# A change to a kernel

A Trainium2 kernel in Tile for eight cores. Each change is traced through the code before it is run; then its result is given, and at the end why.

## The inputs

From the reference program:

~~~python
kernel_name = 'mk_adaln_ffn_d1_seqx_r4_b4e9ee'
~~~

The reference program's inputs, by name, type and shape, before any split over the cores:

~~~text
x: bfloat16 [32, 64, 512]
cond_1024: bfloat16 [32, 256]
L0_cond_W3: bfloat16 [256, 512]
L0_cond_b3: bfloat16 [512]
L0_cond_W2: bfloat16 [512, 512]
L0_cond_b2: bfloat16 [512]
L0_ffn_W_fc: bfloat16 [2048, 512]
L0_ffn_W_proj: bfloat16 [512, 2048]
~~~

## The kernel

This version passes the check below.

~~~python
import concourse.bass as bass
import concourse.tile as tile
from concourse import mybir
from concourse.libnrt import PhysicalAddress, get_dma_mask_from_physical, logical_to_physical_core_id
from concourse.masks import make_identity
BF = mybir.dt.bfloat16
F32 = mybir.dt.float32
ALU = mybir.AluOpType
ACT = mybir.ActivationFunctionType
ENG = mybir.EngineType
ALL = ("core_a", "core_b", "hbm")
GROUPS = [list(range(8))]
PIECES = [(0, 0, 512), (1, 0, 256), (1, 256, 512)]
def chip_of(arm):
    me = arm.logical % 8
    phys = [logical_to_physical_core_id(arm.logical - me + r, arm.node_id_4, trn_type="TRN2") for r in range(8)]
    return me, [PhysicalAddress.from_phys(p) for p in phys]
def lowest(mask, n):
    got = 0
    while n:
        low = mask & -mask
        got, mask, n = got | low, mask ^ low, n - 1
    return got
def input_shard_spec():
    return {
        "x": (ALL, None, None),
        "cond_1024": (ALL, None),
        "L0_ffn_W_fc": (ALL, None),
        "L0_ffn_W_proj": (None, ALL),
    }
def kernel(tc, ins, outs):
    nc = tc.nc
    out = outs[0]
    x, cond = ins["x"], ins["cond_1024"]
    W3, b3, W2, b2 = (ins["L0_cond_" + k] for k in ("W3", "b3", "W2", "b2"))
    wfc, wpj = ins["L0_ffn_W_fc"], ins["L0_ffn_W_proj"]
    with tc.sbuf_pool(name="sb", bufs=1) as sb, tc.psum_pool(name="ps", bufs=8) as ps:
        mine = [sb.tile([128, 512], BF, name=f"mine{c}") for c in range(4)]
        every = [sb.tile([128, 8, 512], BF, name=f"every{c}") for c in range(4)]
        ot = [sb.tile([128, c1 - c0], BF, name=f"ot{i}") for i, (t, c0, c1) in enumerate(PIECES)]
        fin = [sb.tile([128, 8, c1 - c0], BF, name=f"fin{i}") for i, (t, c0, c1) in enumerate(PIECES)]
        wf = [sb.tile([128, 512], BF, name=f"wf{j}") for j in range(2)]
        wp = sb.tile([128, 4, 256], BF, name="wp")
        rows = sb.tile([16, 128], BF, name="rows")
        xt = sb.tile([128, 2, 512], BF, name="xt")
        W3t = sb.tile([128, 2, 512], BF, name="W3t")
        W2t = sb.tile([128, 4, 512], BF, name="W2t")
        ident = sb.tile([128, 128], BF, name="ident")
        make_identity(nc, ident[:])
        gmean = sb.tile([128, 128], BF, name="gmean")
        ones = sb.tile([128, 1], BF, name="ones")
        mix = sb.tile([128, 128], BF, name="mix")
        with tc.manual_schedule(engines={ENG.SP, ENG.Activation, ENG.DVE}):
            for j in range(2):
                nc.sync.dma_start(out=wf[j][:], in_=wfc[j * 128:(j + 1) * 128, :])
            nc.sync.dma_start(out=xt[:], in_=x.rearrange("b s d -> (b s) d").rearrange("(t p) d -> p t d", p=128))
            nc.scalar.dma_start(out=rows[0:8, :], in_=cond.rearrange("b (k p) -> (b k) p", p=128))
            nc.scalar.dma_start(out=rows[8:12, :], in_=b3.rearrange("(k p) -> k p", p=128))
            nc.scalar.dma_start(out=rows[12:16, :], in_=b2.rearrange("(k p) -> k p", p=128))
            nc.scalar.preload_act_table(ACT.Sqrt)
            nc.sync.dma_start(out=W3t[:], in_=W3.rearrange("(k p) d -> p k d", p=128))
            nc.sync.dma_start(out=W2t[:], in_=W2.rearrange("(k p) d -> p k d", p=128))
            nc.sync.dma_start(out=wp[:], in_=wpj.rearrange("(i p) h -> p i h", p=128))
            first = nc.sync.partition_id() == 0
            nc.vector.memset(gmean[:], 0.0)
            for a in range(2):
                nc.vector.memset(gmean[a * 64:(a + 1) * 64, a * 64:(a + 1) * 64], 1.0 / 128)
            nc.vector.memset(ones[:], 1.0)
            nc.vector.tensor_scalar(mix[:], ident[:], 64.0, None, op0=ALU.mult)
            for a in range(2):
                blk = mix[a * 64:(a + 1) * 64, a * 64:(a + 1) * 64]
                nc.vector.tensor_scalar(blk, blk, 1.0, None, op0=ALU.add)
        blocks = [[wf[j][:, k * 128:(k + 1) * 128] for k in range(4)] for j in range(2)]
        blocks += [[wp[:, i, k * 128:(k + 1) * 128] for i in range(4)] for k in range(2)]
        a2, sg, sc, m = ([sb.tile([128, 512], BF, name=f"{n}{c}") for c in range(4)] for n in ("a2", "sg", "sc", "m"))
        pt, pm = [None] * 4, [None] * 4
        def turn(c):
            pt[c] = ps.tile([128, 512], BF, name="pt", tag="work")
            for i, blk in enumerate(blocks[c]):
                nc.tensor.transpose(pt[c][:, i * 128:(i + 1) * 128], blk, ident[:])
            nc.scalar.activation(a2[c][:], pt[c][:], ACT.Abs, scale=2.0)
            nc.scalar.activation(sg[c][:], pt[c][:], ACT.Sign)
        def mean(c):
            pm[c] = ps.tile([128, 512], F32, name="pm", tag="work")
            nc.tensor.matmul(pm[c][:], lhsT=gmean[:], rhs=a2[c][:], start=True, stop=True)
        def ternary(c):
            nc.vector.tensor_scalar(sc[c][:], pm[c][:], 1e-8, None, op0=ALU.max)
            nc.vector.tensor_tensor(m[c][:], a2[c][:], sc[c][:], op=ALU.is_gt)
            nc.vector.tensor_tensor(m[c][:], m[c][:], sg[c][:], op=ALU.mult)
            nc.vector.tensor_tensor(mine[c][:], m[c][:], sc[c][:], op=ALU.mult)
        colT = sb.tile([128, 8], BF, name="colT")
        bias = sb.tile([128, 8], F32, name="bias")
        qe = sb.tile([128, 4, 4], F32, name="qe")
        xx = sb.tile([128, 4, 256], BF, name="xx")
        y = sb.tile([128, 4, 256], BF, name="y")
        h2 = sb.tile([128, 16, 256], BF, name="h2")
        sq = sb.tile([128, 16, 256], BF, name="sq")
        rs = sb.tile([128, 2], F32, name="rs")
        px, py = [None] * 4, [None] * 4
        with tc.collective(replica_groups=GROUPS, shared_outs=[e[:] for e in every + fin],
                           sems=4 + len(PIECES)) as cc:
            with tc.manual_schedule(engines={ENG.PE, ENG.Activation, ENG.DVE}):
                turn(0)
                mean(0)
                turn(1)
                ternary(0)
                mean(1)
                prow = ps.tile([128, 16], BF, name="prow", tag="work")
                nc.tensor.transpose(prow[:], rows[:], ident[0:16, 0:16])
                nc.vector.tensor_copy(colT[:], prow[:, 0:8])
                nc.vector.tensor_copy(bias[:], prow[:, 8:16])
                ternary(1)
                for dc in range(4):
                    px[dc] = ps.tile([128, 256], F32, name="px", tag="work")
                    for t in range(2):
                        nc.tensor.matmul(px[dc][:, t * 128:(t + 1) * 128], lhsT=xt[:, t, dc * 128:(dc + 1) * 128],
                                         rhs=mix[:], start=True, stop=True)
                pq = ps.tile([128, 4, 4], F32, name="pq", tag="work")
                cq = colT[:].rearrange("p (b k) -> p k b", k=2)
                for dc in range(4):
                    for k in range(2):
                        nc.tensor.matmul(pq[:, dc, :], lhsT=W3t[:, k, dc * 128:(dc + 1) * 128], rhs=cq[:, k, :],
                                         start=(k == 0), stop=(k == 1))
                    nc.scalar.activation(qe[:, dc, :], pq[:, dc, :], ACT.Relu, bias=bias[:, dc:dc + 1])
                    nc.vector.tensor_tensor(
                        xx[:, dc, :].rearrange("p (b s) -> p b s", s=64),
                        px[dc][:].rearrange("p (b s) -> p b s", s=64),
                        qe[:, dc, :].unsqueeze(2).to_broadcast([128, 4, 64]), op=ALU.mult)
                for dc in range(4):
                    for ec in range(4):
                        if dc == 0:
                            py[ec] = ps.tile([128, 256], F32, name="py", tag="work")
                        nc.tensor.matmul(py[ec][:], lhsT=W2t[:, dc, ec * 128:(ec + 1) * 128], rhs=xx[:, dc, :],
                                         start=(dc == 0), stop=(dc == 3))
                for ec in range(4):
                    nc.scalar.activation(y[:, ec, :], py[ec][:], ACT.Relu, bias=bias[:, 4 + ec:5 + ec])
                turn(2)
                mean(2)
                turn(3)
                ternary(2)
                mean(3)
                ternary(3)
                for c in range(4):
                    inc = cc.remote_dma_broadcast_einops(every[c][:], mine[c][:], remote_sem=cc.sems[c],
                                                         repeat="R p f -> S p R f")
                    cc.wait_inc(cc.sems[c], inc, acquire=[every[c][:]])
                for c in range(16):
                    ph = ps.tile([128, 256], F32, name="ph", tag="work")
                    for dk in range(4):
                        nc.tensor.matmul(ph[:], lhsT=every[c // 8][:, c % 8, dk * 128:(dk + 1) * 128], rhs=y[:, dk, :],
                                         start=(dk == 0), stop=(dk == 3))
                    r = sb.tile([128, 256], BF, name="r", tag="r", bufs=3)
                    nc.scalar.activation(r[:], ph[:], ACT.Relu)
                    nc.vector.tensor_tensor(h2[:, c, :], r[:], r[:], op=ALU.mult)
                    nc.vector.tensor_tensor(sq[:, c, :], h2[:, c, :], h2[:, c, :], op=ALU.mult)
                for i, (t, c0, c1) in enumerate(PIECES):
                    po = ps.tile([128, c1 - c0], F32, name="po", tag="work")
                    for c in range(16):
                        nc.tensor.matmul(po[:], lhsT=h2[:, c, t * 128:(t + 1) * 128],
                                         rhs=every[2 + c // 8][:, c % 8, c0:c1],
                                         start=(c == 0), stop=(c == 15))
                        if i == 0 and c == 12:
                            pss = ps.tile([128, 2], F32, name="pss", tag="work")
                            for u in range(2):
                                for e in range(16):
                                    nc.tensor.matmul(pss[:, u:u + 1], lhsT=sq[:, e, u * 128:(u + 1) * 128],
                                                     rhs=ones[:], start=(e == 0), stop=(e == 15))
                            nc.vector.tensor_scalar(rs[:], pss[:], 1.0 / 2048, 1.1920928955078125e-07,
                                                    op0=ALU.mult, op1=ALU.add)
                            nc.scalar.activation(rs[:], rs[:], ACT.Sqrt)
                            nc.vector.reciprocal(rs[:], rs[:])
                    nc.vector.scalar_tensor_tensor(out=ot[i][:], in0=po[:], scalar=rs[:, t:t + 1],
                                                   in1=xt[:, t, c0:c1], op0=ALU.mult, op1=ALU.add)
            ov = out.rearrange("b s d -> (b s) d").rearrange("(r t p) d -> p r t d", r=8, p=128)
            for i, (t, c0, c1) in enumerate(PIECES):
                for arm in tc.SwitchCoreId([ENG.Pool]):
                    me, cores = chip_of(arm)
                    if me:
                        cc.remote_dma(fin[i][:, me, :], ot[i][:], remote_sem=cc.sems[4 + i], pid=cores[0].pnc,
                                      routing_id=cores[0].rid,
                                      dma_engine_mask=lowest(get_dma_mask_from_physical(cores[me].phys, cores[0].phys), 8))
                    else:
                        cc.wait_inc(cc.sems[4 + i], 7 * 8, acquire=[fin[i][:]])
                nc.sync.dma_start(out=ov[:, 0, t, c0:c1], in_=ot[i][:])
                nc.sync.dma_start(out=ov[:, 1:, t, c0:c1], in_=fin[i][:, 1:, :], cond=first,
                                  bounds_check="skip_entire_dma")
~~~

## The check

Each version is built for the chip and then run in the instruction-level simulator with its race detector on. The run must end, and the outputs must be finite and agree with the reference within bounds. A version can fail by a data race, a semaphore race, a deadlock, NaN or inf, wrong values, a read of memory that it has not written, or a refusal by the build. The simulator fills memory that was never written with NaN and refuses most reads of bytes that still belong to an earlier tile. Tile gives a tile its slot at its first write; tiles of one tag take their slots in the order in which the code first writes them, while other ready work may be reordered; a deadlock over slots is found when the kernel is built. The race detector takes semaphore waits and drains, with what follows from them, as order. Queue order serves between TensorE's matmuls and transposes, except in the row-tile case below; on another engine it does not order a compute instruction's write after an earlier compute instruction's read, whatever the distance. It also counts as data races, when nothing orders them, two engines on one PSUM bank and 32-partition quadrant, reads included; two matmuls from different row tiles of one tiling mode into one bank and quadrant; and two Pool instructions in which different Q7 cores both read or both write the same 16 partitions, the cores being counted from each operand's start partition. A wait on an engine's compute instruction covers its earlier compute instructions. Most reads of SBUF or PSUM bytes last written under another tensor's name are refused, padding included.

## Change 1, to the kernel above

~~~diff
--- before.py
+++ after.py
@@ -10,7 +10,7 @@
 ENG = mybir.EngineType
 ALL = ("core_a", "core_b", "hbm")
 GROUPS = [list(range(8))]
-PIECES = [(0, 0, 512), (1, 0, 256), (1, 256, 512)]
+PIECES = [(0, 0, 512), (1, 0, 256), (1, 256, 384), (1, 384, 512)]
 def chip_of(arm):
     me = arm.logical % 8
     phys = [logical_to_physical_core_id(arm.logical - me + r, arm.node_id_4, trn_type="TRN2") for r in range(8)]
@@ -50,15 +50,16 @@
         gmean = sb.tile([128, 128], BF, name="gmean")
         ones = sb.tile([128, 1], BF, name="ones")
         mix = sb.tile([128, 128], BF, name="mix")
+        for dst, src in ((rows[0:8, :], cond.rearrange("b (k p) -> (b k) p", p=128)),
+                         (rows[8:12, :], b3.rearrange("(k p) -> k p", p=128)),
+                         (rows[12:16, :], b2.rearrange("(k p) -> k p", p=128))):
+            nc.gpsimd.dma_start(out=dst, in_=src)
         with tc.manual_schedule(engines={ENG.SP, ENG.Activation, ENG.DVE}):
-            for j in range(2):
-                nc.sync.dma_start(out=wf[j][:], in_=wfc[j * 128:(j + 1) * 128, :])
+            nc.scalar.preload_act_table(ACT.Sqrt)
+            nc.sync.dma_start(out=wf[0][:], in_=wfc[0:128, :])
             nc.sync.dma_start(out=xt[:], in_=x.rearrange("b s d -> (b s) d").rearrange("(t p) d -> p t d", p=128))
-            nc.scalar.dma_start(out=rows[0:8, :], in_=cond.rearrange("b (k p) -> (b k) p", p=128))
-            nc.scalar.dma_start(out=rows[8:12, :], in_=b3.rearrange("(k p) -> k p", p=128))
-            nc.scalar.dma_start(out=rows[12:16, :], in_=b2.rearrange("(k p) -> k p", p=128))
-            nc.scalar.preload_act_table(ACT.Sqrt)
             nc.sync.dma_start(out=W3t[:], in_=W3.rearrange("(k p) d -> p k d", p=128))
+            nc.sync.dma_start(out=wf[1][:], in_=wfc[128:256, :])
             nc.sync.dma_start(out=W2t[:], in_=W2.rearrange("(k p) d -> p k d", p=128))
             nc.sync.dma_start(out=wp[:], in_=wpj.rearrange("(i p) h -> p i h", p=128))
             first = nc.sync.partition_id() == 0
@@ -73,97 +74,141 @@
         blocks = [[wf[j][:, k * 128:(k + 1) * 128] for k in range(4)] for j in range(2)]
         blocks += [[wp[:, i, k * 128:(k + 1) * 128] for i in range(4)] for k in range(2)]
         a2, sg, sc, m = ([sb.tile([128, 512], BF, name=f"{n}{c}") for c in range(4)] for n in ("a2", "sg", "sc", "m"))
-        pt, pm = [None] * 4, [None] * 4
-        def turn(c):
-            pt[c] = ps.tile([128, 512], BF, name="pt", tag="work")
-            for i, blk in enumerate(blocks[c]):
-                nc.tensor.transpose(pt[c][:, i * 128:(i + 1) * 128], blk, ident[:])
-            nc.scalar.activation(a2[c][:], pt[c][:], ACT.Abs, scale=2.0)
-            nc.scalar.activation(sg[c][:], pt[c][:], ACT.Sign)
-        def mean(c):
-            pm[c] = ps.tile([128, 512], F32, name="pm", tag="work")
-            nc.tensor.matmul(pm[c][:], lhsT=gmean[:], rhs=a2[c][:], start=True, stop=True)
-        def ternary(c):
-            nc.vector.tensor_scalar(sc[c][:], pm[c][:], 1e-8, None, op0=ALU.max)
-            nc.vector.tensor_tensor(m[c][:], a2[c][:], sc[c][:], op=ALU.is_gt)
-            nc.vector.tensor_tensor(m[c][:], m[c][:], sg[c][:], op=ALU.mult)
-            nc.vector.tensor_tensor(mine[c][:], m[c][:], sc[c][:], op=ALU.mult)
         colT = sb.tile([128, 8], BF, name="colT")
         bias = sb.tile([128, 8], F32, name="bias")
         qe = sb.tile([128, 4, 4], F32, name="qe")
         xx = sb.tile([128, 4, 256], BF, name="xx")
         y = sb.tile([128, 4, 256], BF, name="y")
-        h2 = sb.tile([128, 16, 256], BF, name="h2")
-        sq = sb.tile([128, 16, 256], BF, name="sq")
+        r = [sb.tile([128, 256], BF, name=f"r{c}") for c in range(16)]
+        h2 = [sb.tile([128, 256], BF, name=f"h{c}") for c in range(16)]
+        sq = [sb.tile([128, 256], BF, name=f"sq{c}") for c in range(16)]
         rs = sb.tile([128, 2], F32, name="rs")
-        px, py = [None] * 4, [None] * 4
+        def bank(shape, dtype=F32):
+            return ps.tile(shape, dtype, name="bank", tag="bank")
+        pt, pm, px, py = [None] * 4, [None] * 4, [None] * 2, [None] * 4
+        pt[0], pm[0] = bank([128, 512], BF), bank([128, 512])
+        prow, pq = bank([128, 16], BF), bank([128, 4, 4])
+        pt[1], pm[1] = bank([128, 512], BF), bank([128, 512])
+        px = [bank([128, 2, 256]) for _ in range(2)]
+        def warm(p, n):
+            for _ in range(n):
+                nc.tensor.matmul(p[:, 0:128], lhsT=gmean[:], rhs=gmean[:], start=True, stop=True)
+        def turn(c):
+            for i, blk in enumerate(blocks[c]):
+                nc.tensor.transpose(pt[c][:, i * 128:(i + 1) * 128], blk, ident[:])
+        def absolute(c):
+            nc.scalar.activation(a2[c][:], pt[c][:], ACT.Abs, scale=2.0)
+        def sign(c):
+            nc.scalar.activation(sg[c][:], pt[c][:], ACT.Sign)
+        def mean(c):
+            nc.tensor.matmul(pm[c][:], lhsT=gmean[:], rhs=a2[c][:], start=True, stop=True)
+        def floor(c):
+            nc.vector.tensor_scalar(sc[c][:], pm[c][:], 1e-8, None, op0=ALU.max)
+        def ternary(c):
+            nc.vector.tensor_tensor(m[c][:], a2[c][:], sc[c][:], op=ALU.is_gt)
+            nc.vector.tensor_tensor(m[c][:], m[c][:], sg[c][:], op=ALU.mult)
+            nc.vector.tensor_tensor(mine[c][:], m[c][:], sc[c][:], op=ALU.mult)
         with tc.collective(replica_groups=GROUPS, shared_outs=[e[:] for e in every + fin],
                            sems=4 + len(PIECES)) as cc:
             with tc.manual_schedule(engines={ENG.PE, ENG.Activation, ENG.DVE}):
+                warm(pm[0], 17)
                 turn(0)
+                absolute(0)
+                sign(0)
+                warm(pm[0], 6)
+                for dc in range(4):
+                    for t in range(2):
+                        nc.tensor.matmul(px[dc // 2][:, dc % 2, t * 128:(t + 1) * 128],
+                                         lhsT=xt[:, t, dc * 128:(dc + 1) * 128], rhs=mix[:], start=True, stop=True)
                 mean(0)
-                turn(1)
-                ternary(0)
-                mean(1)
-                prow = ps.tile([128, 16], BF, name="prow", tag="work")
+                floor(0)
                 nc.tensor.transpose(prow[:], rows[:], ident[0:16, 0:16])
                 nc.vector.tensor_copy(colT[:], prow[:, 0:8])
                 nc.vector.tensor_copy(bias[:], prow[:, 8:16])
-                ternary(1)
-                for dc in range(4):
-                    px[dc] = ps.tile([128, 256], F32, name="px", tag="work")
-                    for t in range(2):
-                        nc.tensor.matmul(px[dc][:, t * 128:(t + 1) * 128], lhsT=xt[:, t, dc * 128:(dc + 1) * 128],
-                                         rhs=mix[:], start=True, stop=True)
-                pq = ps.tile([128, 4, 4], F32, name="pq", tag="work")
+                ternary(0)
+                turn(1)
+                absolute(1)
                 cq = colT[:].rearrange("p (b k) -> p k b", k=2)
                 for dc in range(4):
                     for k in range(2):
                         nc.tensor.matmul(pq[:, dc, :], lhsT=W3t[:, k, dc * 128:(dc + 1) * 128], rhs=cq[:, k, :],
                                          start=(k == 0), stop=(k == 1))
+                for dc in range(4):
                     nc.scalar.activation(qe[:, dc, :], pq[:, dc, :], ACT.Relu, bias=bias[:, dc:dc + 1])
                     nc.vector.tensor_tensor(
                         xx[:, dc, :].rearrange("p (b s) -> p b s", s=64),
-                        px[dc][:].rearrange("p (b s) -> p b s", s=64),
+                        px[dc // 2][:, dc % 2, :].rearrange("p (b s) -> p b s", s=64),
                         qe[:, dc, :].unsqueeze(2).to_broadcast([128, 4, 64]), op=ALU.mult)
+                sign(1)
+                mean(1)
+                floor(1)
+                ternary(1)
                 for dc in range(4):
                     for ec in range(4):
                         if dc == 0:
-                            py[ec] = ps.tile([128, 256], F32, name="py", tag="work")
+                            py[ec] = bank([128, 256])
                         nc.tensor.matmul(py[ec][:], lhsT=W2t[:, dc, ec * 128:(ec + 1) * 128], rhs=xx[:, dc, :],
                                          start=(dc == 0), stop=(dc == 3))
                 for ec in range(4):
                     nc.scalar.activation(y[:, ec, :], py[ec][:], ACT.Relu, bias=bias[:, 4 + ec:5 + ec])
+                pt[2], pm[2], pt[3], pm[3] = bank([128, 512], BF), bank([128, 512]), bank([128, 512], BF), bank([128, 512])
                 turn(2)
+                turn(3)
+                absolute(2)
+                sign(2)
                 mean(2)
-                turn(3)
+                floor(2)
                 ternary(2)
-                mean(3)
-                ternary(3)
-                for c in range(4):
+                def share(c):
                     inc = cc.remote_dma_broadcast_einops(every[c][:], mine[c][:], remote_sem=cc.sems[c],
                                                          repeat="R p f -> S p R f")
                     cc.wait_inc(cc.sems[c], inc, acquire=[every[c][:]])
-                for c in range(16):
-                    ph = ps.tile([128, 256], F32, name="ph", tag="work")
+                for c in range(3):
+                    share(c)
+                def fc(c):
+                    ph = bank([128, 256])
                     for dk in range(4):
                         nc.tensor.matmul(ph[:], lhsT=every[c // 8][:, c % 8, dk * 128:(dk + 1) * 128], rhs=y[:, dk, :],
                                          start=(dk == 0), stop=(dk == 3))
-                    r = sb.tile([128, 256], BF, name="r", tag="r", bufs=3)
-                    nc.scalar.activation(r[:], ph[:], ACT.Relu)
-                    nc.vector.tensor_tensor(h2[:, c, :], r[:], r[:], op=ALU.mult)
-                    nc.vector.tensor_tensor(sq[:, c, :], h2[:, c, :], h2[:, c, :], op=ALU.mult)
+                    nc.scalar.activation(r[c][:], ph[:], ACT.Relu)
+                def square(c):
+                    nc.vector.tensor_tensor(h2[c][:], r[c][:], r[c][:], op=ALU.mult)
+                def fourth(c, act):
+                    if act:
+                        nc.scalar.activation(sq[c][:], h2[c][:], ACT.Square)
+                    else:
+                        nc.vector.tensor_tensor(sq[c][:], h2[c][:], h2[c][:], op=ALU.mult)
+                fc(0)
+                fc(1)
+                absolute(3)
+                sign(3)
+                mean(3)
+                floor(3)
+                ternary(3)
+                share(3)
+                for c in range(2, 16):
+                    fc(c)
+                    square(c - 2)
+                    if c >= 9:
+                        fourth(2 * (c - 9), False)
+                        fourth(2 * (c - 9) + 1, True) if 2 * (c - 9) + 1 < c - 3 else None
+                square(14)
+                square(15)
+                done = {2 * (c - 9) for c in range(9, 16)} | {2 * (c - 9) + 1 for c in range(9, 16) if 2 * (c - 9) + 1 < c - 3}
+                for c in range(16):
+                    if c not in done:
+                        fourth(c, c % 2 == 1)
                 for i, (t, c0, c1) in enumerate(PIECES):
-                    po = ps.tile([128, c1 - c0], F32, name="po", tag="work")
+                    po = bank([128, c1 - c0])
                     for c in range(16):
-                        nc.tensor.matmul(po[:], lhsT=h2[:, c, t * 128:(t + 1) * 128],
+                        nc.tensor.matmul(po[:], lhsT=h2[c][:, t * 128:(t + 1) * 128],
                                          rhs=every[2 + c // 8][:, c % 8, c0:c1],
                                          start=(c == 0), stop=(c == 15))
                         if i == 0 and c == 12:
-                            pss = ps.tile([128, 2], F32, name="pss", tag="work")
+                            pss = bank([128, 2])
                             for u in range(2):
                                 for e in range(16):
-                                    nc.tensor.matmul(pss[:, u:u + 1], lhsT=sq[:, e, u * 128:(u + 1) * 128],
+                                    nc.tensor.matmul(pss[:, u:u + 1], lhsT=sq[e][:, u * 128:(u + 1) * 128],
                                                      rhs=ones[:], start=(e == 0), stop=(e == 15))
                             nc.vector.tensor_scalar(rs[:], pss[:], 1.0 / 2048, 1.1920928955078125e-07,
                                                     op0=ALU.mult, op1=ALU.add)
@@ -181,6 +226,6 @@
                                       dma_engine_mask=lowest(get_dma_mask_from_physical(cores[me].phys, cores[0].phys), 8))
                     else:
                         cc.wait_inc(cc.sems[4 + i], 7 * 8, acquire=[fin[i][:]])
-                nc.sync.dma_start(out=ov[:, 0, t, c0:c1], in_=ot[i][:])
+                nc.scalar.dma_start(out=ov[:, 0, t, c0:c1], in_=ot[i][:])
                 nc.sync.dma_start(out=ov[:, 1:, t, c0:c1], in_=fin[i][:, 1:, :], cond=first,
                                   bounds_check="skip_entire_dma")
~~~

### Trace

**Step 1. Hunks in order.**
- `PIECES`: three entries become four. This touches `ot`, `fin`, `sems=4 + len(PIECES)`, `shared_outs` and the last loop.
- The `rows` loads move to `nc.gpsimd`, before the first manual block. `preload_act_table` moves first and the `wf[1]` load goes later.
- `h2`, `sq` and `r` become 16 tiles each. PSUM tag `work` becomes `bank`, still `bufs=8`; `pt`, `pm`, `prow`, `pq` and `px` are made early. `px` becomes two tiles `[128, 2, 256]`.
- New `warm`; `turn` and `ternary` are split into `absolute`, `sign`, `floor`.
- The compute order changes, and `share(3)` comes after `fc(1)`.
- `fourth` is divided between DVE and ACT.
- The store of `ot[i]` moves to `nc.scalar`.

**Step 2. Pieces.** The ranges are (0, 0..512), (1, 0..256), (1, 256..384), (1, 384..512). Together they cover 2 x 512 columns once each. Does each piece have its own semaphore? `cc.sems[4 + i]` uses indices 4..7, and `sems` is 8. Each of seven senders uses `lowest(..., 8)` engines, and core 0 waits for `7 * 8` per piece; nothing in that count depends on width. `fin[3]` is `[128, 8, 128]`, matching `ot[3]` at `[128, 128]`. Any upper limit on `sems` is not in the printed lines. The stores write disjoint column ranges of `ov`.

**Step 3. Loads.** `rows[0:8]`, `rows[8:12]` and `rows[12:16]` are all 16 partitions, written once each before `nc.tensor.transpose(prow[:], rows[:], ...)`. SBUF from DRAM with no cast is legal on the Pool queue as on ACT. The only reader is PE, which Tile makes wait on all three DMAs. `wf[1]` is read by `turn(1)` alone, and its DMA is still in the program.

**Step 4. PSUM slots.** First writes in code order: `pm[0]` (through `warm`), `pt[0]`, `px[0]`, `px[1]`, `prow`, `pt[1]`, `pq`, `pm[1]`. That is exactly eight tiles, so all fit without a release.
The ninth is `py[0]`. Can its slot be waited on for ever? By then `floor(0)`, `sign(0)` and the `prow` copies stand earlier in their queues, and none of them needs `py`. The tenth to twelfth need three more of the eight; all eight have last readers (those and `qe`, `xx`, `sign(1)`, `floor(1)`) that precede `py` in program order.
Then come `pt[2]`, `pt[3]`, `pm[2]`, `ph0`, `ph1`, `pm[3]`. Here `pt[3]` is held until `sign(3)`, which waits for `turn(3)` on PE and for earlier ACT work. Its bank being held leaves seven for `pm[2]`, `ph0`, `ph1` and `pm[3]`.

**Step 5. Queue cycles in the first half.** PE: warm, turn 0, warm, px, mean 0, prow, turn 1, pq, mean 1, py. ACT: absolute 0, sign 0, absolute 1, four `qe`, sign 1, `y`. DVE: floor 0, `colT`, `bias`, ternary 0, four `xx`, floor 1, ternary 1.
`pq` needs `colT`, which needs floor 0 and prow: both earlier on PE. `qe` needs `pq` and `bias`; `mean(1)` follows `pq` and needs absolute 1, ahead of `qe`. Every arrow points backward in program order.

**Step 6. Contents of shared banks.** Does `warm` spoil `pm[0]`? It writes columns 0..127 with `start=True`, and `mean(0)` rewrites all 512 with `start=True` before `floor(0)` reads. `gmean` is filled by memsets first.
In `px[0]`, four single matmuls each use `start=True`. As the Trainium skill's PSUM page states, such a start clears bits over the bank, not data, so the earlier 128 columns survive. A tile is 2 x 256 x 4 = 2048 bytes, one bank. In `pq`, each two-matmul group closes before the next opens; all PE writes now precede the ACT reads, and Tile orders the two engines on the bank. `py` groups interleave, but lie in four separate banks.

**Step 7. Second half and the cores.** `fc(0)` on PE waits for `every[0]`, hence for `share(0)` on every core. Could `share(3)`, now behind `fc(1)`, close a cycle among cores? `mine[3]` needs `mean(3)`, after `fc(0)` and `fc(1)`, which read only `every[0]`. Each core's `mine[0]` is made by `ternary(0)`, before any wait on a peer. Pool's waits for `sems[0..2]` need `mine[0..2]`, and `ternary(2)` also precedes every `fc`. The chain ends.
ACT here: `y`, absolute 2, sign 2, `r[0]`, `r[1]`, absolute 3, sign 3, `r[2]`; `mean(3)` on PE comes after `fc(1)`, so it finds absolute 3 reachable.

**Step 8. Loop of `fourth`.** c=2 gives `square(0)`; c=9 gives `square(7)`, DVE `fourth(0)`, and 1 < 6 gives ACT `fourth(1)`. c=13 gives `square(11)`, 8, and 9 < 10 gives 9. c=14 gives 10, and 11 < 11 fails. c=15 gives `square(13)` and 12; 13 < 12 fails. Then `square(14)` and `square(15)`.
Done: evens 0..12 and 1, 3, 5, 7, 9. Remaining: 11, 13, 15 on ACT and 14 on DVE. All 16 `sq` tiles are written once, each after its `h2`. ACT Square from SBUF to bf16 SBUF is the same product. Whether Square sits in the preloaded table set is not printed; the ScalarE page says the compiler inserts a needed load, so a miss costs time.

**Step 9. Tail.** `po` of piece 0 is a full bank; `pss` is another bank, opened at c=12, and its `u` groups run one after the other. It waits on `sq` from ACT and DVE, none of which needs `po`. `rs` comes before the first `scalar_tensor_tensor` in DVE order, with Tile's semaphores. That instruction has one PSUM tensor, `po`, and one SBUF tensor.
The ACT store of `ot[i]` follows that DVE write; Pool's remote send also only reads `ot[i]`. These two reads of `ot[i]` do not conflict.

**Step 10. Space.** `h2` and `sq` keep 8 KiB each; `r` grows from 1.5 to 8 KiB. With `every` at 32 KiB and `fin` at 16 KiB, the growth is far from the limit.

**Step 11. Weighing.** No fault was found. The riskiest new access is `fc(0)` on PE ahead of `share(3)`; it is closed by `every[c // 8]`, which for c below 8 depends on `share(0)` only. The unseen points are the builder's limit on `sems` and its Pool scheduling. The forecast is that the version will pass.

Verdict before the run: it passes the check (chance of passing: 83 in 100).

### Result

The version passed the check.

## Why change 1 passed

A near version read memory that it had not written, or went out of bounds:

~~~text
concourse.bass_interp.WorkerFailure: Worker process crashed during simulation: 2 (exit code 1), 4 (exit code 1), 8 (exit code 1)
Worker 2 raised RuntimeError: Attempt to read data for sbuf tensor mine3_103 (id: 9) accessed memory that's uninitialized
(The other workers' errors are in this exception's `raised`, and on stderr.)
~~~

From that version to this one:

~~~diff
--- before.py
+++ after.py
@@ -160,8 +160,10 @@
                 floor(2)
                 ternary(2)
-                for c in range(4):
+                def share(c):
                     inc = cc.remote_dma_broadcast_einops(every[c][:], mine[c][:], remote_sem=cc.sems[c],
                                                          repeat="R p f -> S p R f")
                     cc.wait_inc(cc.sems[c], inc, acquire=[every[c][:]])
+                for c in range(3):
+                    share(c)
                 def fc(c):
                     ph = bank([128, 256])
@@ -184,4 +186,5 @@
                 floor(3)
                 ternary(3)
+                share(3)
                 for c in range(2, 16):
                     fc(c)
~~~

One place where the change could break was the share of `mine[3]`. The change makes `mine[3]` late: `ternary(3)` now stands after `fc(1)`, while `mine[0]` to `mine[2]` are ready at `ternary(2)`. Tile takes dependencies from program order, so a send written above `ternary(3)` has no earlier write to wait for. The passing lines are `for c in range(3):` with `share(c)`, and `share(3)` directly below `ternary(3)`, so the broadcast from `mine[3]` follows its DVE write.

The near version kept `for c in range(4):` right after `ternary(2)`; its send of `mine[3]` came above the tile's only write. Its message, `Attempt to read data for sbuf tensor mine3_103`, names that source. The rule comes from the code and this message: a read must follow, in the code, the write that fills it.

In the kernel before the change, `ternary(3)` stood above `for c in range(4):`, which protected the same loop. Placing `share(3)` late also holds up no `fc`. `cc.wait_inc` only declares a count, so before the end of the kernel only readers of `every[3]` wait for it, and these are the `po` matmuls at c = 8 to 15; `fc` reads `every[0]` and `every[1]`.

On a chip. No chip run of this version is shown, and a pass in the simulator leaves that open.

The trace in hindsight. Step 7 came nearest: it follows `mine[3]` to `mean(3)` and the `fc` calls to `every[0]`. It asked about a cycle, though, and no step says that `share(3)` must stand below `ternary(3)`, the fault of the near version.

Step 5 is false in "`colT`, which needs floor 0 and prow: both earlier on PE": `floor` is `nc.vector.tensor_scalar`, on DVE; the matching PE work is `mean(0)` and the `prow` transpose. The arrows still point backward.

Step 7 is false in "Pool's waits for `sems[0..2]`": `cc.wait_inc` with defaults executes nothing and holds no engine, so it puts no wait for those counts on Pool.

The result settles the doubts on eight `sems` and on Pool scheduling, which step 11 left to unprinted code.

To carry over. When a change moves one producer below a loop that sends every buffer, check for each index that its send stands below its write in the code, besides checking for cycles.
